# A change to a kernel

A Trainium2 kernel in raw Bass. Each change is traced through the code before it is run; then its result is given, and at the end why.

## The inputs

The reference program's inputs, by name, type and shape:

~~~text
x: float32 [3125, 256]
src: int32 [50000]
dst: int32 [50000]
edge_type_16: int32 [50000]
edge_type_8: int32 [50000]
edge_weight: float32 [50000]
node_type_4: int32 [3125]
L0_gnn_task_embedding: float32 [256]
L0_gnn_edge_emb: float32 [16, 256]
L0_gnn_msg_W: float32 [256, 256]
L0_gnn_msg_b: float32 [256]
L0_gnn_att_W1: float32 [1024, 256]
L0_gnn_att_b1: float32 [256]
L0_gnn_att_W2: float32 [256, 1]
L0_gnn_att_b2: float32 [1]
L0_gnn_edge_scale: float32 []
L0_gnn_ma_W1: float32 [256, 512]
L0_gnn_ma_b1: float32 [512]
L0_gnn_ma_W2: float32 [512, 512]
L0_gnn_ma_b2: float32 [512]
L0_gnn_up_W1: float32 [512, 256]
L0_gnn_up_b1: float32 [256]
L0_gnn_up_W2: float32 [256, 256]
L0_gnn_up_b2: float32 [256]
L0_gnn_ua_W1: float32 [256, 512]
L0_gnn_ua_b1: float32 [512]
L0_gnn_ua_W2: float32 [512, 512]
L0_gnn_ua_b2: float32 [512]
L0_gnn_ln_g: float32 [256]
L0_gnn_ln_b: float32 [256]
L1_gnn_k_linears: float32 [4, 256, 256]
L1_gnn_q_linears: float32 [4, 256, 256]
L1_gnn_v_linears: float32 [4, 256, 256]
L1_gnn_a_linears: float32 [4, 256, 256]
L1_gnn_relation_att: float32 [8, 4, 64, 64]
L1_gnn_relation_msg: float32 [8, 4, 64, 64]
L1_gnn_relation_pri: float32 [8, 4]
L1_gnn_skip: float32 [4]
L2_gnn_W: float32 [8, 256, 64]
L2_gnn_a: float32 [8, 128]
L2_gnn_Wo: float32 [512, 256]
L2_gnn_bo: float32 [256]
L3_gnn_weight: float32 [8, 8192]
~~~

## The kernel

This version passes the check below. Parts that the changes do not touch are left out, as marked.

~~~python
from contextlib import ExitStack
import concourse.bass as bass
from concourse import mybir
F32 = mybir.dt.float32
I32 = mybir.dt.int32
BF16 = mybir.dt.bfloat16
U16 = mybir.dt.uint16
ALU = mybir.AluOpType
ACT = mybir.ActivationFunctionType
AX_X = mybir.AxisListType.X
P = 128
N = 3125
NT = -(-N // P)
NP = NT * P
FULL = (NT - 1) * P
D = 256
KD = D // P
E = 50000
ET = 16
NR = 8
NTY = 4
H1, DK = 4, 64
H2, HID = 8, 64
W2 = H2 * HID
NB, SUB = 8, 32
MH = 4
G2, GW2 = H2 // MH, MH * (1 + HID)
LANES = 8
HALVES = 2
TURN = LANES * HALVES
NCH = -(-(-(-(E + NT * (P - 1)) // P)) // TURN) * TURN
# ... lines 32 to 34 left out
R_SRC, R_REL, R_DST, R_TYPE, R_W, R_KEY = range(6)
GRP_T = 8
GRP_H = 4
# ... lines 38 to 42 left out
class At:
    def __init__(self, i, phase, halves, lane, lanes):
        self.i, self.phase, self.half, self.lane = i, phase, phase % halves, lane
        self.item = i * (lanes * halves) + (phase * lanes + lane)
        self.back = phase // halves
    def turns(self, per, plus):
        return self.i * per + (self.back * per + plus)
class Steps:
    def __init__(self, b, name, lanes, halves=1, skewed=False, last_first=False):
        self.last_first = last_first
        if lanes == TL:
            before, b.node_steps = b.node_steps, self
            self.lane = before.lane if before else [b.sem(f"node_lane{j}") for j in range(lanes)]
            self.base = before.base + before.n * (NT // TL) + 1 if before else 0
        else:
            self.lane, self.base = [b.sem(f"{name}_lane{j}") for j in range(lanes)], 0
        self.halves, self.list, self.n, self.ticks, self.skewed = halves, [], 0, b.ticks, skewed
    def add(self, engine, run, after=None, apart=False, side=False, early=False):
# ... lines 61 to 77 left out
    def queue(self, name, eng, i, phases=(0, 1, -1)):
# ... lines 79 to 99 left out
class Build:
    def __init__(self, nc, ins, out, ctx):
        self.nc, self.ins, self.out, self.ctx = nc, ins, out, ctx
        sb = self.sb
        self.ticks, self.node_steps = self.sem("ticks"), None
        self.arrived = [[self.sem(f"rows{h}{j}") for j in range(LANES)] for h in range(HALVES)]
        self.past = 0
        self.stored, self.stores = [self.sem(f"stored{j}") for j in range(TL)], 16
        self.s_met = self.sem("records_on_chip")
        self.weighted, self.summed, self.added = (self.sem(f"sum_{n}") for n in ("weighted", "summed", "added"))
        self.met = sb("met", [P, NCH, REC], I32)
        self.tile_of = sb("tile_of", [1, NCH], I32)
        self.xs = sb("xs", [P, NT, D])
        self.iota = sb("iota", [P, P])
        self.iota_b = sb("iota_b", [P, P], BF16)
        self.ident = sb("ident", [P, P])
        self.ident_b = sb("ident_b", [P, P], BF16)
        self.ones = sb("ones", [P, P])
        self.eps, self.part_f, self.part_type = sb("eps", [P, 1]), sb("part_f", [P, 1]), sb("part_type", [P, 1])
        self.ps = self.ctx.enter_context(nc.psum_tensor("ps", [P, 8, BANK], F32))
    def sb(self, name, shape, dt=F32, ctx=None):
        return (ctx or self.ctx).enter_context(self.nc.sbuf_tensor(name, shape, dt))
    def sem(self, name):
        return self.ctx.enter_context(self.nc.semaphore(name))
    def dram(self, name, shape, dt=F32):
        return self.nc.dram_tensor(name, shape, dt, kind="Internal").ap()
# ... lines 126 to 138 left out
def on_all(v, parts=P):
# ... lines 140 to 143 left out
    for dst, src in pairs:
        eng.dma_start(dst, src, allow_slow_non_contiguous=True).then_inc(sem, 16)
# ... lines 146 to 148 left out
BLK = 16
N_BLK = -(-RC // BLK)
class Ranks:
    def __init__(self, b, ctx):
        sb = lambda n, s, d=F32: b.sb(n, s, d, ctx)
        self.ctx = ctx
        self.rec, self.dst_f = sb("rec", [P, RC, REC], I32), sb("dst_f", [P, RC])
        self.hi = sb("hi_hot", [P, RC, NT], BF16)
        self.lo_hot, self.lo_b = sb("lo_hot", [P, 2, BLK, P], BF16), sb("lo_b", [P, RC], BF16)
        self.before, self.above = sb("before_p", [P, P], BF16), sb("above", [P, P])
        self.part_f, self.total = b.part_f, sb("total", [P, NT])
        self.chunk_f = sb("chunk_f", [NT, NCH])
        self.lo_dram = b.dram("lo_rows", [RC, P], BF16)
        self.dst_dram = b.dram("dst_rows", [RC, P], U16)
    def open_places(self, b, spare):
        sb = lambda n, s, d=F32: b.sb(n, s, d, self.ctx)
        self.rows = sb("rows", [P, RC], I32)
        self.turn = sb("turn", [P, 2, BLK, 2, NT], BF16)
        flat, at = spare.rearrange("p a n -> p (a n)"), 2 * BLK * 2 * NT
# ... lines 168 to 171 left out
        self.lo_t, self.lo_row, self.dst_row = (t.rearrange("p (h c q) -> p h c q", h=2, c=BLK) for t in
                                                (pairs[0], pairs[1], pairs[2].bitcast(U16)))
# ... lines 174 to 178 left out
def lo_one_hots(e, b, r, blk):
    n, c0 = columns_of(blk), blk * BLK
    return e.tensor_tensor(r.lo_hot[:, blk % 2, 0:n, :], b.iota_b[:, :].unsqueeze(1).to_broadcast([P, n, P]),
                           r.lo_b[:, c0:c0 + n].unsqueeze(2).to_broadcast([P, n, P]), ALU.is_equal)
def sort_edges(b, r, load_more):
    nc, ins, ps = b.nc, b.ins, b.ps
    dst_loaded, rest_loaded, dve, made, pool = (b.sem(n) for n in ("dst_loaded", "edge_loaded", "edge_dve", "edge_made", "edge_pool"))
    hot_made, hot_used, counted, placed, starts = (b.sem(n) for n in ("h_hot_made", "h_hot_used", "h_counted", "h_placed", "h_starts"))
    filled, rows_turned, rows_kept, turn_in = b.sem("tails_filled"), b.sem("rows_turned"), b.sem("rows_kept"), b.sem("turn_in")
    with ExitStack() as own, nc.Block() as block:
        sb = lambda n, s, d=F32: b.sb(n, s, d, own)
# ... lines 190 to 205 left out
        def _(e):
            e.wait_ge(filled, 1)
            for name in ("dst", "src", "edge_type_8", "edge_type_16", "edge_weight"):
                flat = ins[name]
# ... lines 210 to 243 left out
        def _(e):
# ... lines 245 to 272 left out
            e.tensor_scalar(hi_i[:, :], raw["dst"][:, :], 7, None, ALU.arith_shift_right)
            step(e.tensor_scalar(lo_i[:, :], raw["dst"][:, :], P - 1, None, ALU.bitwise_and))
# ... lines 275 to 277 left out
            e.tensor_copy(r.dst_f[:, :], raw["dst"][:, :])
# ... lines 279 to 292 left out
            H = ps[:, 4, 0:BLK * NT].rearrange("d (j t) -> d t j", j=BLK)
            e.wait_ge(counted, 1)
            step(e.tensor_copy(held[:, :, :], H))
            flat = lambda t: t[:, :, :].rearrange("d t j -> d (t j)")
# ... lines 297 to 341 left out
class Ranking:
    def __init__(self, b, r):
        self.b, self.r = b, r
        sem = lambda n: b.sem(f"rank_{n}")
        self.row_in = [sem("row_in0"), sem("row_in1")]
        self.lo_t_made, self.lo_hot_made = sem("lo_t_made"), sem("lo_hot_made")
        self.high, self.low, self.looked, self.moved = sem("high"), sem("low"), sem("looked"), sem("moved")
        self.ranked, self.multiplied, self.chosen = sem("ranked"), sem("multiplied"), sem("chosen")
        self.index, self.rows_made = sem("index"), sem("rows_made")
        self.scattered = [sem(f"scattered{k}") for k in range(4)]
        self.tiles = sem("tiles")
        self.chunk_f, self.reached = r.chunk_f, r.reached
    def sync(self, e):
        r = self.r
        for blk in range(N_BLK):
            n, c0 = columns_of(blk), blk * BLK
# ... lines 358 to 395 left out
    def vector(self, e):
        b, r = self.b, self.r
        def choose(blk):
            n, c0, h = columns_of(blk), blk * BLK, blk % 2
# ... lines 400 to 427 left out
        for blk in range(N_BLK):
            n, c0, h = columns_of(blk), blk * BLK, blk % 2
# ... lines 430 to 482 left out
def node_pass(b, steps, before={}, after={}):
# ... lines 484 to 502 left out
def norm_steps(b, steps, src, dst, stat, apart=False):
# ... lines 504 to 510 left out
    nc, ins, ps = b.nc, b.ins, b.ps
    steps = Steps(b, "film", 1)
    ld = b.sem("film_loaded")
    sb = lambda n, s, d=F32: b.sb(n, s, d, own)
# ... lines 515 to 523 left out
    S = lambda f: (lambda e, at: f(e))
# ... lines 525 to 604 left out
def turn_tile(b, steps, xt, x_t, engine="scalar"):
# ... lines 606 to 615 left out
class SlotRows:
    def __init__(self, b, own):
        self.b = b
        self.dst, self.kind = b.dram("slot_rows", [NCH, P], BF16), b.dram("type_rows", [NCH, P], BF16)
        self.kept_rows = [b.sb(n, [CP, CG, P], BF16, own) for n in ("slot_rows_sb", "type_rows_sb")]
        self.turned, self.kept, self.stored = (b.sem(f"slots_{n}") for n in ("turned", "kept", "stored"))
# ... lines 622 to 634 left out
        for n, (dram, kept) in enumerate(((self.dst, self.kept_rows[0]), (self.kind, self.kept_rows[1]))):
# ... lines 636 to 638 left out
class Messages:
    RING = LANES * HALVES
# ... lines 641 to 643 left out
    def __init__(self, b, own, acc, table, parts, w, slot_rows):
        sem, sb = (lambda n: b.sem(f"edge0_{n}")), (lambda n, s, d=F32: b.sb(f"{n}0", s, d, own))
        self.b, self.acc, self.table, self.parts, self.w, self.slot_rows = b, acc, table, parts, w, slot_rows
        self.arrived = [s for half in b.arrived for s in half]
        self.before = b.past
        b.past += -(-NCH // self.RING)
        self.rows = sb("rows_in", [P, self.RING, 2 * D + ET])
        self.dst_row, self.type_row = sb("dst_row", [P, 2, GRP_T, P], BF16), sb("type_row", [3 * ET, 2, GRP_T, P], BF16)
        self.hot_t, self.kind_t = sb("hot_t", [P, 2, GRP_T, P], BF16), sb("kind_t", [3 * ET, 2, GRP_T, P], BF16)
        self.z, self.hot_w = sb("z", [P, 3, 2, D]), sb("hot_w", [P, self.AHEAD, P])
        self.dots, self.bend, self.weight = (sb(n, [P, 3, GRP_H]) for n in ("dots", "bend", "weight"))
        self.row_in = [sem("row_in0"), sem("row_in1")]
        self.hot_t_made, self.fetched, self.joined, self.active = sem("hot_t_made"), sem("fetched"), sem("joined"), sem("active")
        self.dotted, self.scaled, self.turned, self.kinds = sem("dotted"), sem("scaled"), sem("turned"), sem("kinds")
        self.weighted, self.summed, self.added = b.weighted, b.summed, b.added
# ... lines 659 to 672 left out
    def scalar(self, e):
        b, w = self.b, self.w
        for t in range(self.PAIRS + 2):
# ... lines 676 to 689 left out
            for n in (2 * (t - 2), 2 * (t - 2) + 1):
                if n >= self.AHEAD:
                    e.wait_ge(self.summed, n - self.AHEAD + 1)
# ... lines 693 to 696 left out
    def tensor(self, e):
        b, w = self.b, self.w
        regs, at = [e.alloc_register(f"edge0_t{j}") for j in range(8)], []
        def fetch(p):
            nonlocal at
            if p >= len(self.FETCH):
                e.wait_ge(self.joined, p - len(self.FETCH) + 1)
            for n in (2 * p, 2 * p + 1):
                if n % GRP_T == 0:
                    e.wait_ge(self.hot_t_made, 2 * (n // GRP_T + 1))
                    e.load(regs, b.tile_of[0:1, n:n + GRP_T])
                    at = [e.snap(r, min_val=0, max_val=NT - 1) for r in regs]
                half, k = n // GRP_T % 2, n % GRP_T
                out = b.ps[:, self.FETCH[p % 2], n % 2 * D:(n % 2 + 1) * D]
                row = b.tile(self.parts, at[k])
                for m in range(3):
                    e.matmul(out, self.hot_t[:, half, k, :], row[:, m * D:(m + 1) * D], start=(m == 0), stop=False)
                last = e.matmul(out, self.kind_t[:, half, k, :], w.ce3[:, :], start=False, stop=True)
            last.then_inc(self.fetched, 1)
        fetch(0)
        for t in range(self.PAIRS + 3):
# ... lines 718 to 729 left out
            for n in (2 * (t - 3), 2 * (t - 3) + 1):
# ... lines 731 to 735 left out
                e.matmul(b.ps[:, 4 + n % 4, 0:D + ET], self.hot_w[:, n % self.AHEAD, :],
                         self.rows[:, n % self.RING, D:2 * D + ET], start=True, stop=True).then_inc(self.summed, 1)
    def vector(self, e):
        b, w = self.b, self.w
        regs, at = [e.alloc_register(f"edge0_v{j}") for j in range(8)], []
        def turned_hots(g):
            e.wait_ge(self.row_in[g % 2], 32 * (g // 2 + 1))
            if g >= 2:
                e.wait_ge(self.fetched, (g - 1) * GRP_T // 2)
                e.wait_ge(self.turned, (g - 1) * GRP_T // GRP_H)
            e.tensor_scalar(self.hot_t[:, g % 2, :, :], self.dst_row[:, g % 2, :, :], b.part_f[:, :], None, ALU.is_equal
                            ).then_inc(self.hot_t_made, 1)
            e.tensor_scalar(self.kind_t[:, g % 2, :, :], self.type_row[:, g % 2, :, :], b.part_type[0:3 * ET, :], None, ALU.is_equal
                            ).then_inc(self.hot_t_made, 1)
        def add(n):
# ... lines 751 to 754 left out
            e.wait_ge(self.summed, n + 1)
# ... lines 756 to 761 left out
        for t in range(self.PAIRS + 4):
            if t % 4 == 1 and t // 4 + 1 < NCH // GRP_T:
                turned_hots(t // 4 + 1)
            if t < self.PAIRS:
                for n in (2 * t, 2 * t + 1):
                    e.wait_ge(self.arrived[n % self.RING], 16 * (self.before + n // self.RING + 1))
                e.wait_ge(self.fetched, t + 1)
# ... lines 769 to 773 left out
            if t % 2 and t < self.PAIRS:
# ... lines 775 to 777 left out
                e.tensor_tensor(self.rows[:, s:s + GRP_H, 2 * D:2 * D + ET], b.iota[:, 0:ET].unsqueeze(1).to_broadcast([P, GRP_H, ET]),
                                kind.to_broadcast([P, GRP_H, ET]), ALU.is_equal).then_inc(self.kinds, 1)
# ... lines 780 to 793 left out
    def launch(self):
        with self.b.nc.Block() as block:
            block.gpsimd(self.gpsimd)
            block.sync(self.sync)
            block.scalar(self.scalar)
            block.vector(self.vector)
            block.tensor(self.tensor)
def layer0(b):
    nc, ins = b.nc, b.ins
    with ExitStack() as ctx:
        sb = lambda n, s, d=F32, c=ctx: b.sb(n, s, d, c)
# ... lines 805 to 819 left out
        table = b.dram("table0", [NP, 2 * D])
# ... lines 821 to 854 left out
        acc = sb("acc0", [P, NT, D + ET])
# ... lines 856 to 922 left out
RING = 36
WIN = 16
NW = NCH // WIN
assert NW * WIN == NCH and CG * CP == NCH and RING % 2 == 0
class Segments:
    def __init__(self, b, ctx, slot_rows):
        sb = lambda n, s, d=F32: b.sb(n, s, d, ctx)
        self.seams, self.whole, self.through = (sb(n, [H2, NCH], BF16) for n in ("seams", "whole", "through"))
        self.opens = sb("opens", [H2, NW])
        self.masks = {h: b.dram(f"masks{h}", [NCH * h, 4 * P], BF16) for h in (H1, H2)}
        self.dst_rows = slot_rows.dst
        self.ends = b.dram("chunk_ends", [3, NCH])
        shared = [s for half in b.arrived for s in half]
        self.arrived = shared + [b.sem(f"slot{k}") for k in range(len(shared), RING)]
        self.before = [b.past] * len(shared) + [0] * (RING - len(shared))
        self.uses = [len(range(k, 2 * NCH, RING)) for k in range(len(shared))]
        b.past = [b.past + n for n in self.uses]
        self.passes, self.sems = 0, {}
        self.b = b
        self.turned, self.kept, self.stored, self.back = (b.sem(f"segments_{n}") for n in ("turned", "kept", "stored", "back"))
    def tensor(self, e, b):
        for bank, word in ((4, R_KEY), (5, R_DST)):
            for g in range(CG):
                last = e.transpose(b.ps[0:CP, bank, g * P:(g + 1) * P],
                                   b.met[:, g * CP:(g + 1) * CP, word].bitcast(F32), b.ident[:, :])
        last.then_inc(self.turned, 1)
    def sem(self, name):
        if name not in self.sems:
            self.sems[name] = self.b.sem(f"attend_{name}")
        return self.sems[name]
    def open_tables(self, b, own):
        sb = lambda n, s, d=F32: b.sb(n, s, d, own)
# ... lines 955 to 957 left out
        self.first, self.last, self.local_f = (sb(f"seg_{k}", [H2, NCH]) for k in ("first", "last", "open"))
    def vector(self, e, b):
        kept, n = self.kept, [0]
        key, segs, same = self.key, self.segs, self.same
        def step(last, wait=True):
# ... lines 963 to 980 left out
        e.wait_ge(self.back, 16 * 3)
# ... lines 982 to 988 left out
    def sync(self, e):
        e.wait_ge(self.kept, 3)
        flat = self.segs[:, :, :, :].rearrange("p g m q -> p g (m q)")
# ... lines 992 to 995 left out
        for h, dram in self.masks.items():
            rows = dram.rearrange("(g p h) f -> h p g f", g=CG, h=h)
            for k in range(h):
                e.dma_start(rows[k], flat).then_inc(self.stored, 16)
                n += 1
        e.wait_ge(self.stored, 16 * n)
        e.dma_start(self.first[:, :], on_all(self.ends[0], H2)).then_inc(self.back, 16)
        e.dma_start(self.last[:, :], on_all(self.ends[1], H2)).then_inc(self.back, 16)
        e.dma_start(self.local_f[:, :], on_all(self.ends[2], H2)).then_inc(self.back, 16)
        e.wait_ge(self.back, 48)
class Attend:
    def __init__(self, b, seg, own, name, heads, acc, table, word, stride, parts, lent=0):
        sb = lambda n, s, d=F32: b.sb(f"{name}_{n}", s, d, own)
        sem = seg.sem
        self.b, self.seg, self.heads, self.acc, self.table, self.word = b, seg, heads, acc, table, word
        self.parts, self.rows_n = parts, WIN * heads
        self.c0, self.w0, self.g0 = seg.passes * NCH, seg.passes * NW, seg.passes * NCH // GRP_T
        seg.passes += 1
        R, H = self.rows_n, heads
# ... lines 1015 to 1021 stand in the diff
        self.run, self.most, self.most_1, self.most_2 = (sb(n, [R, P]) for n in ("run", "most", "most_1", "most_2"))
        self.k1, self.of_head, self.to_rows = sb("k1", [R, WIN]), sb("of_head", [R, H]), sb("to_rows", [H, R])
        self.k1_t = sb("k1_t", [WIN, WIN, H])
        self.ends_in, self.picked, self.edge = sb("ends_in", [R, 2, WIN]), sb("picked", [R, 2, WIN]), sb("edge", [R, 2])
        self.carry = sb("carry", [H, 2, WIN + 1])
        self.onto, self.lead, self.past, self.tail = (sb(n, [H, WIN]) for n in ("onto", "lead", "past", "tail"))
        self.last_in, self.first_last = sb("last_in", [H, WIN]), sb("first_last", [H, 2, WIN])
# ... lines 1029 to 1035 stand in the diff
        self.chain, self.exped, self.kept_r = sem("chain"), sem("exped"), sem("kept_r")
        self.hot_made, self.weighed, self.weighed_v = sem("hot_made"), sem("weighed"), sem("weighed_v")
        self.summed, self.added, self.rescaled = sem("summed"), sem("added"), sem("rescaled")
        self.prep = b.sem(f"{name}_constants")
    STEPS = ("run", "most", "ends_in", "open", "carry", "onto", "lead", "past", "tail", "last_in", "through", "first",
             "picked", "edge", "most_1", "most_2", "fall", "below", "diag")
    def chained(self, w, name):
        return (self.w0 + w) * len(self.STEPS) + self.STEPS.index(name) + 1
    def here(self, n):
        return 16 * (self.seg.before[self.slot(n)] + (self.c0 + n) // RING + 1)
    def slot(self, n):
        return (self.c0 + n) % RING
    def rows(self, s, n=1):
        own = RING - self.lent
        part, at = (self.own_rows[:, :, :], s) if s < own else (self.lent_rows, s - own)
        return part[:, at:at + n, :]
    def row(self, n, a, z):
        return self.rows(self.slot(n))[:, :, a:z].rearrange("p a b -> p (a b)")
    def pieces(self, w):
        out, k = [], 0
        while k < WIN:
            s = self.slot(w * WIN + k)
            end = RING - self.lent if s < RING - self.lent else RING
# ... lines 1059 to 1062 left out
    def gpsimd(self, e):
        b = self.b
        for n in range(NCH):
            if n >= RING and n % 2 == 0:
                e.wait_ge(self.summed, self.c0 + n - RING + 2)
            self.lend(e, n)
# ... lines 1069 to 1076 stand in the diff
            if w >= 2:
                e.wait_ge(self.chain, self.chained(w - 2, "most_2"))
            r0 = w * WIN * H
            e.dma_start(self.mask[:, w % 2, :, :].rearrange("r m q -> r (m q)"),
                        seg.masks[H][r0:r0 + WIN * H, :]).then_inc(self.mask_in[w % 2], 16)
            for g in range(w * WIN // GRP_T, (w + 1) * WIN // GRP_T):
                if g >= 2:
                    e.wait_ge(self.hot_t_made, self.g0 + g - 1)
                e.dma_start(self.dst_row[:, g % 2, :, :].rearrange("p c q -> p (c q)"),
                            on_all(seg.dst_rows[g * GRP_T:(g + 1) * GRP_T, :].rearrange("c q -> (c q)"))).then_inc(self.row_in[g % 2], 16)
    def constants_vector(self, e):
        b, H, R = self.b, self.heads, self.rows_n
# ... lines 1089 to 1092 left out
        e.tensor_copy(self.k1_t[:, :, :], b.ident[0:WIN, 0:WIN].unsqueeze(2).to_broadcast([WIN, WIN, H])).then_inc(self.prep, 1)
        e.wait_ge(self.prep, 2)
        e.tensor_copy(self.of_head[:, :], b.ps[0:R, self.SMALL, 0:H])
        e.tensor_copy(self.k1[:, :], b.ps[0:R, self.SMALL, 32:32 + WIN]).then_inc(self.prep, 1)
        e.wait_ge(self.prep, 3)
    def constants_tensor(self, e):
        b, H, R = self.b, self.heads, self.rows_n
        e.wait_ge(self.prep, 1)
        e.matmul(b.ps[0:R, self.SMALL, 0:H], self.to_rows[:, :], b.ident[0:H, 0:H], start=True, stop=True)
        e.matmul(b.ps[0:R, self.SMALL, 32:32 + WIN], self.k1_t[:, :, :].rearrange("a k j -> a (k j)"), b.ident[0:WIN, 0:WIN],
                 start=True, stop=True).then_inc(self.prep, 1)
        e.wait_ge(self.prep, 3)
    def slots(self, e, regs, n):
        e.load(regs, self.b.tile_of[0:1, n:n + len(regs)])
        return [e.snap(r, min_val=0, max_val=NT - 1) for r in regs]
    def vector(self, e):
        b, seg, H, R = self.b, self.seg, self.heads, self.rows_n
        regs = [e.alloc_register(f"{self.name}_v{j}") for j in range(8)]
        at = {}
# ... lines 1112 to 1127 stand in the diff
            tile = b.tile(self.acc, at["slots"][n % 8])
            if n % WIN == 0:
                w = n // WIN
                e.wait_ge(self.scale_out, self.w0 + w + 1)
                if n:
                    e.wait_ge(self.added, self.c0 + n)
                self.rescale(e, tile, b.ps[:, self.SMALL, 128:128 + H]).then_inc(self.rescaled, 1)
                e.wait_ge(self.rescaled, self.w0 + w + 1)
            e.wait_ge(self.summed, self.c0 + n + 1)
            if n % WIN:
                e.wait_ge(self.added, self.c0 + n)
            self.add_up(e, tile, n).then_inc(self.added, 1)
        def chain(w, i, late):
# ... lines 1141 to 1153 left out
                step("run", e.tensor_tensor_scan(self.run[:, :], mask(0), b.ps[0:R, self.TURN, 0:P], -BIG, ALU.add, ALU.max))
# ... lines 1155 to 1204 left out
            if at == (15, True):
# ... lines 1206 to 1208 left out
                step("below", e.tensor_tensor(self.below[:, :], self.score[:, :], b.ps[:, self.BACK, 0:R], ALU.subtract))
        def scale_in(w):
            e.wait_ge(self.kept_r, self.w0 + w + 1)
            e.tensor_scalar(self.diag[:, :], b.ident[0:H, 0:H], self.keep_r[:, :], None, ALU.mult).then_inc(self.chain, 1)
        turned_hot(0)
        for w in range(NW + 1):
# ... lines 1215 to 1222 stand in the diff
                if n >= 0 and i == 0:
                    scale_in(w - 1)
                if n >= 2:
                    add(n - 2)
                if w < NW:
                    if i == 1:
                        turned_hot(w * WIN // GRP_T + 1)
# ... lines 1230 to 1232 left out
                if i == 13 and w + 1 < NW:
                    turned_hot((w + 1) * WIN // GRP_T)
        add(NCH - 2)
# ... lines 1236 to 1241 stand in the diff
                if n >= 0:
# ... lines 1243 to 1248 stand in the diff
                    e.wait_ge(self.chain, self.chained(w, "below"))
                    for k, m, s in self.pieces(w):
                        last = e.activation(self.weights(s, m), self.scores_of(self.below, k, m), ACT.Exp)
                    last.then_inc(self.exped, 1)
    def tensor(self, e):
        b, H, R = self.b, self.heads, self.rows_n
# ... lines 1255 to 1260 stand in the diff
                e.wait_ge(self.hot_made, (self.c0 + n) // GRP_H + 1)
            self.wait_weighed_v(e, n)
            if n >= 2:
                e.wait_ge(self.added, self.c0 + n - 1)
            self.sum_up(e, n, self.hot[:, n // GRP_H % 2, n % GRP_H, :]).then_inc(self.summed, 1)
        def chain(w, i):
            small = b.ps[:, self.SMALL, :]
            flat = lambda t: t[:, :, :].rearrange("r a k -> r (a k)")
            if i == 8:
                e.wait_ge(self.scored, self.scored_by(w))
                e.transpose(b.ps[0:R, self.TURN, 0:P], self.score[:, :], b.ident[:, :]).then_inc(self.turned, 1)
            if i == 10:
                e.wait_ge(self.chain, self.chained(w, "ends_in"))
                e.matmul(small[0:H, 0:2 * WIN], self.of_head[:, :], flat(self.ends_in), start=True, stop=True).then_inc(self.ends_out, 1)
            if i == 13:
                e.wait_ge(self.chain, self.chained(w, "first"))
                e.matmul(small[0:R, 64:64 + 2 * WIN], self.to_rows[:, :], flat(self.first_last), start=True, stop=True).then_inc(self.spread, 1)
            if i == 14:
                e.wait_ge(self.chain, self.chained(w, "most_2"))
                e.transpose(b.ps[:, self.BACK, 0:R], self.most_2[:, :], b.ident[0:R, 0:R]).then_inc(self.turned_back, 1)
        def scale_up(w):
            small = b.ps[:, self.SMALL, :]
# ... lines 1283 to 1286 left out
            e.matmul(small[:, 128:128 + H], self.other[0:1, :], b.ones[0:1, 0:H], start=False, stop=True).then_inc(self.scale_out, 1)
        def fetch_pair(w, j):
# ... lines 1289 to 1301 stand in the diff
                    fetch_pair(w + 1, 0)
                if w < NW:
# ... lines 1304 to 1306 left out
        total(NCH - 1)
    def launch(self, also_sync=None, done_sync=None, before_vector=None):
        with self.b.nc.Block() as block:
            block.gpsimd(self.gpsimd)
            @block.sync
            def _(e):
                if also_sync:
                    also_sync(e)
                self.sync(e)
                if done_sync:
                    done_sync(e)
            block.scalar(self.scalar)
            block.vector(lambda e: ((before_vector(e) if before_vector else None), self.vector(e)))
# ... lines 1320 to 1342 stand in the diff
        return (w + 1) * (WIN // 2)
    def weights(self, s, m):
# ... lines 1345 to 1347 left out
    def fetch(self, e, n, hot_t, tile):
        pair = n // 2
        if n % 2 == 0:
            e.wait_ge(self.hot_t_made, (self.c0 + n) // GRP_T + 1)
            if pair >= 2:
                e.wait_ge(self.product, pair - 1)
        out = self.b.ps[:, pair % 2, n % 2 * D:(n % 2 + 1) * D]
        row = self.b.tile(self.parts, tile)
        for k in range(3):
            last = e.matmul(out, hot_t, row[:, k * D:(k + 1) * D], start=(k == 0), stop=(k == 2))
        if n % 2:
            last.then_inc(self.fetched, 1)
    def score_vector(self, e, w, j):
# ... lines 1361 to 1363 left out
        for m in (n, n + 1):
            e.wait_ge(self.seg.arrived[self.slot(m)], self.here(m))
        if pair >= 2:
            e.wait_ge(self.scored, pair - 1)
        e.wait_ge(self.fetched, self.fetched_by(n + 2))
# ... lines 1369 to 1385 left out
    def sum_up(self, e, n, hot):
        return e.matmul(self.b.ps[:, 2 + n % 2, 0:D + H1], hot, self.row(n, D, 2 * D + H1), start=True, stop=True)
    def add_up(self, e, tile, n):
        return e.tensor_tensor(tile, tile, self.b.ps[:, 2 + n % 2, 0:D + H1], ALU.add)
    def rescale(self, e, tile, scale):
        e.tensor_tensor(tile[:, D:D + H1], tile[:, D:D + H1], scale, ALU.mult)
        value = tile[:, 0:D].rearrange("p (h f) -> p h f", h=H1)
# ... lines 1393 to 1401 stand in the diff
    def scored_by(self, w):
        return w + 1
    def weights(self, s, m):
        return self.rows(s, m).rearrange("p s (g x) -> p s g x", g=G2)[:, :, :, 0:MH]
    def scores_of(self, t, k, m):
        return t[:, k * H2:(k + m) * H2].rearrange("p (s g h) -> p s g h", g=G2, h=MH)
    def fetch(self, e, n, hot_t, tile):
        if n % 2 == 0:
            e.wait_ge(self.hot_t_made, (self.c0 + n) // GRP_T + 1)
            if n % WIN == 0 and n:
                e.wait_ge(self.product, n // WIN)
        row = self.b.tile(self.parts, tile)
        k = n % WIN
        for p in range(3):
            last = e.matmul(self.b.ps[:, 0, k * H2:(k + 1) * H2], hot_t, row[:, p * H2:(p + 1) * H2], start=(p == 0), stop=(p == 2))
        if n % 2:
            last.then_inc(self.fetched, 1)
    def score_vector(self, e, w, j):
        for m in (w * WIN + 2 * j, w * WIN + 2 * j + 1):
            e.wait_ge(self.seg.arrived[self.slot(m)], self.here(m))
        if j < WIN // 2 - 1:
            return
        e.wait_ge(self.fetched, self.fetched_by((w + 1) * WIN))
# ... lines 1425 to 1432 left out
    def weigh_vector(self, e, n):
# ... lines 1434 to 1437 left out
        e.tensor_tensor(value, value, row[:, 0:MH].unsqueeze(2).to_broadcast([P, MH, HID]), ALU.mult).then_inc(self.weighed_v, 1)
# ... lines 1439 to 1452 left out
        at = 2 + 2 * (n % 2)
# ... lines 1454 to 1460 left out
def split_table(b, own, name, src, heads):
    parts = b.sb(f"{name}_parts", [P, NT, 3 * heads], BF16, own)
    split = b.sem(f"{name}_split")
# ... lines 1464 to 1476 left out
    first, per = seen
# ... lines 1478 to 1481 left out
        engine = ("scalar", "vector")[n % 2]
        def evacuate(e, at, o=o, g=g, engine=engine):
# ... lines 1484 to 1508 left out
def layer1(b, w2, seg):
    nc, ins = b.nc, b.ins
    with ExitStack() as ctx:
        sb = lambda n, s, d=F32, c=ctx: b.sb(n, s, d, c)
        types = sb("types", [P, NT, P], BF16)
        q_parts = sb("q_parts", [P, NT, 3 * D], BF16)
        table = b.dram("table1", [NR * NP, 2 * D])
# ... lines 1516 to 1601 left out
        acc = sb("acc1", [P, NT, D + H1])
# ... lines 1603 to 1605 left out
        with ExitStack() as own:
            attend = Attend1(b, seg, own, acc, table, q_parts)
# ... lines 1608 to 1639 left out
class Layer2:
    def __init__(self, b, ctx):
        sb = lambda n, s, d=F32: b.sb(n, s, d, ctx)
        self.dst_score = sb("dst_score", [P, NT, H2])
        self.table = b.dram("table2", [NP, G2 * GW2])
        self.wo, self.bo = sb("wo", [P, W2 // P, D]), sb("bo", [1, D])
        self.wh, self.loaded = sb("wh", [P, KD, H2, HID]), b.sem("l2_loaded")
        self.pairs = [(self.wh[:, k, :, :], b.ins["L2_gnn_W"][:, k * P:(k + 1) * P, :].rearrange("h p o -> p h o")) for k in range(KD)]
        self.pairs += [(self.wo[:, :, :], in_blocks(b.ins["L2_gnn_Wo"])), (self.bo[:, :], row(b.ins["L2_gnn_bo"]))]
def tables2(b, own, steps, w):
    sbo = lambda n, s, d=F32: b.sb(n, s, d, own)
    wa, a_all = sbo("wa2", [P, KD, 2, H2]), sbo("a_all", [P, H2, 2, HID])
    part, prep, a_loaded = sbo("part", [P, H2, HID]), b.sem("l2_prep"), b.sem("l2_a_loaded")
# ... lines 1653 to 1685 left out
    steps.add("scalar", lambda e, at: e.copy(st[:, at.lane, :, MH:GW2], b.ps[:, at.lane, :].rearrange("p (g f) -> p g f", g=G2)))
    def store(e, at):
        e.dma_start(w.table[bass.ds(at.item * P, P), :], st[:, at.lane, :, :].rearrange("p g x -> p (g x)")).then_inc(stored[at.lane], 16)
    steps.add("sync", store, side=True)
    return {"sync": load_a, "vector": score_weights, "tensor": lambda e: e.wait_ge(prep, 4 * KD)}, {"sync": b.wait_stores}
def layer2(b, w2, w3, seg):
    nc, ins = b.nc, b.ins
    dst_score, table, wo, bo = w2.dst_score, w2.table, w2.wo, w2.bo
    with ExitStack() as ctx:
        sb = lambda n, s, d=F32, c=ctx: b.sb(n, s, d, c)
        acc = sb("acc2", [P, NT, G2 * GW2])
# ... lines 1697 to 1703 stand in the diff
            y, low, stat = sbo("y3", [P, TL, D]), sbo("low3", [P, TL, D]), sbo("stat3", [P, TL, 10])
            steps = Steps(b, "post2", TL, skewed=True)
            rows2 = lambda at: b.tile(acc, at.item).rearrange("p (g x) -> p g x", g=G2)
            sums = lambda at: rows2(at)[:, :, MH:GW2].rearrange("p g (h f) -> p g h f", h=MH)
            normalise_steps(b, steps, H2, sums, lambda at: rows2(at)[:, :, 0:MH], den, an,
# ... lines 1709 to 1734 left out
class Layer3:
    def __init__(self, b, ctx):
        self.b, self.loaded, self.zeroed = b, b.sem("l3_loaded"), b.sem("l3_zeroed")
        self.w_rel = b.sb("w_rel", [P, KD, NR, P], F32, ctx)
        self.table = b.dram("table3", [NR * NP, D])
    def zero(self, e):
        e.memset(self.w_rel[:, :, :, :], 0.0).then_inc(self.zeroed, 1)
    def load(self, e):
        per = P // SUB
        weight = self.b.ins["L3_gnn_weight"].rearrange("r (b i o) -> b i r o", b=NB, i=SUB)
        e.wait_ge(self.zeroed, 1)
        n = load_all(e, self.loaded, [(self.w_rel[(n % per) * SUB:(n % per + 1) * SUB, n // per, :, (n % per) * SUB:(n % per + 1) * SUB],
                                       weight[n]) for n in range(NB)])
        e.wait_ge(self.loaded, n)
class Relations:
    RING = LANES * HALVES
    BANKS = 8
    def __init__(self, b, own, acc, table):
        sem, sb = (lambda n: b.sem(f"sum3_{n}")), (lambda n, s, d=F32: b.sb(n, s, d, own))
        self.b, self.acc, self.table = b, acc, table
        self.arrived = [s for half in b.arrived for s in half]
        self.before = b.past
        self.rows = sb("rows_in3", [P, self.RING, D])
        self.hot, self.hot_w = sb("hot3", [P, 2, GRP_H, P]), sb("hot_w3", [P, GRP_H, P])
        self.hot_made = sem("hot_made")
        self.weighted, self.summed, self.added, self.c0 = b.weighted, b.summed, b.added, NCH
        self.opened = sem("opened")
    def gpsimd(self, e):
        for n in range(NCH):
            if n >= self.RING and n % GRP_H == 0:
                e.wait_ge(self.summed, self.c0 + n - self.RING + GRP_H)
            e.indirect_dma_start(self.rows[:, n % self.RING, :], None, self.table,
                                 bass.IndirectOffsetOnAxis(ap=self.b.met[:, n, R_REL:R_REL + 1], axis=0)
                                 ).then_inc(self.arrived[n % self.RING], 16)
    def scalar(self, e):
        b = self.b
        for n in range(NCH):
            if n % GRP_H == 0:
                e.wait_ge(self.hot_made, n // GRP_H + 1)
            if n >= GRP_H:
                e.wait_ge(self.summed, self.c0 + n - GRP_H + 1)
            e.mul(self.hot_w[:, n % GRP_H, :], self.hot[:, n // GRP_H % 2, n % GRP_H, :],
                  b.met[:, n, R_W:R_W + 1].bitcast(F32)).then_inc(self.weighted, 1)
    def tensor(self, e):
        b = self.b
        for n in range(NCH):
            e.wait_ge(self.weighted, self.c0 + n + 1)
            e.wait_ge(self.arrived[n % self.RING], 16 * (self.before[n % self.RING] + n // self.RING + 1))
            if n >= self.BANKS:
                e.wait_ge(self.added, self.c0 + n - self.BANKS + 1)
            e.matmul(b.ps[:, n % self.BANKS, 0:D], self.hot_w[:, n % GRP_H, :], self.rows[:, n % self.RING, :],
                     start=True, stop=True).then_inc(self.summed, 1)
    def vector(self, e):
        b, lag = self.b, GRP_H
        regs, at = [e.alloc_register(f"sum3_v{j}") for j in range(8)], []
        e.memset(self.acc[:, :, :], 0.0).then_inc(self.opened, 1)
        for n in range(NCH + 2 * lag):
            if n < NCH and n % GRP_H == 0:
                g = n // GRP_H
                if g >= 2:
                    e.wait_ge(self.weighted, self.c0 + (g - 1) * GRP_H)
                dst = b.met[:, n:n + GRP_H, R_DST:R_DST + 1].bitcast(F32)
                e.tensor_tensor(self.hot[:, g % 2, :, :], b.iota[:, :].unsqueeze(1).to_broadcast([P, GRP_H, P]),
                                dst.to_broadcast([P, GRP_H, P]), ALU.is_equal).then_inc(self.hot_made, 1)
# ... lines 1799 to 1806 left out
            else:
                e.wait_ge(self.added, self.c0 + m)
            e.wait_ge(self.summed, self.c0 + m + 1)
            tile = b.tile(self.acc, at[m % 8])
            e.tensor_tensor(tile, tile, b.ps[:, m % self.BANKS, 0:D], ALU.add).then_inc(self.added, 1)
    def launch(self):
        with self.b.nc.Block() as block:
            block.gpsimd(self.gpsimd)
            block.scalar(self.scalar)
            block.vector(self.vector)
            block.tensor(self.tensor)
def layer3(b, w3):
    nc, ins = b.nc, b.ins
    with ExitStack() as ctx:
        sb = lambda n, s, d=F32, c=ctx: b.sb(n, s, d, c)
        acc = sb("acc3", [P, NT, D])
        with ExitStack() as own:
            Relations(b, own, acc, w3.table).launch()
        with ExitStack() as own:
# ... lines 1826 to 1829 left out
            def store(e):
                for lane in steps.lane:
                    e.wait_ge(lane, steps.base + steps.n * (NT // TL) + 1)
                e.dma_start(b.out[0:FULL, :].rearrange("(t p) f -> p t f", p=P), b.xs[:, 0:NT - 1, :]).then_inc(stored, 16)
                e.dma_start(b.out[FULL:N, :], b.xs[0:N - FULL, NT - 1, :]).then_inc(stored, 16)
                e.wait_ge(stored, 32)
            node_pass(b, steps, after={"sync": store})
def graph_layers(nc, ins, out):
    with ExitStack() as ctx:
# ... lines 1839 to 1842 left out
        seg, w2 = Segments(b, ctx, slot_rows), Layer2(b, ctx)
        layer1(b, w2, seg)
        w3 = Layer3(b, ctx)
# ... lines 1846 to 1856 left out
def kernel(**inputs):
# ... lines 1858 to 1862 left out
    for name in _INS:
# ... lines 1864 to 1867 left out
        ins[name] = nc.dram_tensor(f"in_{name}", a.shape, mybir.dt.from_np(a.dtype), kind="ExternalInput").ap()
# ... lines 1869 to 1871 left out
~~~

## The check

Each version is built for the chip and then run in the instruction-level simulator with its race detector on. The run must end, and the outputs must be finite and agree with the reference within bounds. A version can fail by a data race, a semaphore race, a deadlock, NaN or inf, wrong values, a read of memory that it has not written, or a refusal by the build. The simulator fills memory that was never written with NaN and refuses most reads of bytes that still belong to an earlier tile. The race detector takes semaphore waits and drains, with what follows from them, as order. Queue order serves between TensorE's matmuls and transposes, except in the row-tile case below; on another engine it does not order a compute instruction's write after an earlier compute instruction's read, whatever the distance. It also counts as data races, when nothing orders them, two engines on one PSUM bank and 32-partition quadrant, reads included; two matmuls from different row tiles of one tiling mode into one bank and quadrant; and two Pool instructions in which different Q7 cores both read or both write the same 16 partitions, the cores being counted from each operand's start partition. A wait on an engine's compute instruction covers its earlier compute instructions. Most reads of SBUF or PSUM bytes last written under another tensor's name are refused, padding included.

## Change 1, to the kernel above

~~~diff
--- before.py
+++ after.py
@@ -1015,7 +1015,10 @@
         self.width = table.shape[1]
         self.own_rows, self.lent_rows = sb("rows", [P, RING - lent, stride]), None
         self.lent, self.stride = lent, stride
-        self.dst_row, self.hot_t = sb("dst_row", [P, 2, GRP_T, P], BF16), sb("hot_t", [P, 2, GRP_T, P], BF16)
+        self.kept_xs, self.away, self.back = b.dram(f"{name}_kept_rows", [P, NT * D]), b.sem(f"{name}_away"), b.sem(f"{name}_back")
+        flat = b.xs[:, :, :].rearrange("p t f -> p (t f)")
+        self.lent_rows = flat[:, 0:self.lent * self.stride].rearrange("p (s f) -> p s f", s=self.lent)
+        self.dst_row, self.hot_t = sb("dst_row", [P, 2, GRP_T, P], BF16), sb("hot_t", [P, 4, GRP_T, P], BF16)
         self.hot = sb("hot", [P, 2, GRP_H, P])
         self.mask = sb("mask", [R, 2, 4, P], BF16)
         self.score, self.below = sb("score", [P, R]), sb("below", [P, R])
@@ -1029,7 +1032,7 @@
         self.fall, self.keep_r, self.diag = sb("fall", [H, 1]), sb("keep_r", [H, 1]), sb("diag", [H, H])
         self.open_hot, self.other = sb("open_hot", [H, P]), sb("other", [H, P])
         self.row_in, self.mask_in = [sem("row_in0"), sem("row_in1")], [sem("mask_in0"), sem("mask_in1")]
-        self.hot_t_made, self.fetched = sem("hot_t_made"), sem("fetched")
+        self.hot_t_made, self.fetched, self.hot_out = sem("hot_t_made"), sem("fetched"), sem("hot_out")
         self.scored, self.product = b.sem(f"{name}_scored"), b.sem(f"{name}_product")
         self.turned, self.ends_out, self.spread, self.turned_back, self.scale_out = (
             sem(n) for n in ("turned", "ends_out", "spread", "turned_back", "scale_out"))
@@ -1069,8 +1072,18 @@
             e.indirect_dma_start(self.row(n, 0, self.width), None, self.table,
                                  bass.IndirectOffsetOnAxis(ap=b.met[:, n, self.word:self.word + 1], axis=0)
                                  ).then_inc(self.seg.arrived[self.slot(n)], 16)
+    def put_away(self, e):
+        e.dma_start(self.kept_xs, self.b.xs[:, :, :].rearrange("p t f -> p (t f)")).then_inc(self.away, 16)
     def lend(self, e, n):
-        return None
+        if n == RING - self.lent:
+            e.wait_ge(self.away, 16)
+    def bring_back(self, e):
+        last = max(n for n in range(NCH) if self.slot(n) >= RING - self.lent)
+        e.wait_ge(self.summed, self.c0 + last + 1)
+        e.dma_start(self.b.xs[:, :, :].rearrange("p t f -> p (t f)"), self.kept_xs).then_inc(self.back, 16)
+        e.wait_ge(self.back, 16)
+    def unturned(self):
+        return self.b.ps[:, self.HOT, 0:GRP_H * P // 2].bitcast(BF16).rearrange("p (c q) -> p c q", c=GRP_H)
     def sync(self, e):
         seg, H = self.seg, self.heads
         for w in range(NW):
@@ -1112,16 +1125,10 @@
         self.constants_vector(e)
         def turned_hot(g):
             e.wait_ge(self.row_in[g % 2], 16 * ((self.g0 + g) // 2 + 1))
-            if g >= 2:
-                e.wait_ge(self.fetched, self.fetched_by((g - 1) * GRP_T))
-            e.tensor_scalar(self.hot_t[:, g % 2, :, :], self.dst_row[:, g % 2, :, :], b.part_f[:, :], None, ALU.is_equal
+            if g >= 4:
+                e.wait_ge(self.hot_out, (self.c0 + (g - 3) * GRP_T) // GRP_H)
+            e.tensor_scalar(self.hot_t[:, g % 4, :, :], self.dst_row[:, g % 2, :, :], b.part_f[:, :], None, ALU.is_equal
                             ).then_inc(self.hot_t_made, 1)
-        def hot_rows(g):
-            if g >= 2:
-                e.wait_ge(self.summed, self.c0 + (g - 1) * GRP_H)
-            dst = b.met[:, g * GRP_H:(g + 1) * GRP_H, R_DST:R_DST + 1].bitcast(F32)
-            e.tensor_tensor(self.hot[:, g % 2, :, :], b.iota[:, :].unsqueeze(1).to_broadcast([P, GRP_H, P]),
-                            dst.to_broadcast([P, GRP_H, P]), ALU.is_equal).then_inc(self.hot_made, 1)
         def add(n):
             if n % 8 == 0:
                 at["slots"] = self.slots(e, regs, n)
@@ -1215,8 +1222,6 @@
             for i in range(WIN):
                 n = WIN * (w - 1) + i
                 if n >= 0:
-                    if n % GRP_H == 0:
-                        hot_rows(n // GRP_H)
                     self.weigh_vector(e, n)
                 if w < NW:
                     chain(w, i, False)
@@ -1236,6 +1241,11 @@
         add(NCH - 1)
     def scalar(self, e):
         H = self.heads
+        def hot_rows(g):
+            if g >= 2:
+                e.wait_ge(self.summed, self.c0 + (g - 1) * GRP_H)
+            e.wait_ge(self.hot_out, self.c0 // GRP_H + g + 1)
+            e.copy(self.hot[:, g % 2, :, :], self.unturned()).then_inc(self.hot_made, 1)
         for w in range(NW + 1):
             for i in range(WIN):
                 n = WIN * (w - 1) + i
@@ -1243,6 +1253,8 @@
                     if i == 0:
                         e.wait_ge(self.exped, self.w0 + w)
                     self.weigh_scalar(e, n)
+                if n % GRP_H == 2 and 0 <= n // GRP_H + 1 < NCH // GRP_H:
+                    hot_rows(n // GRP_H + 1)
                 if w < NW and i == 15:
                     e.wait_ge(self.chain, self.chained(w, "fall"))
                     e.activation(self.keep_r[:, :], self.fall[:, :], ACT.Exp, scale=-1.0).then_inc(self.kept_r, 1)
@@ -1255,6 +1267,12 @@
         regs = [e.alloc_register(f"{self.name}_t{j}") for j in range(8)]
         self.at = {}
         self.constants_tensor(e)
+        def turn_hot(g):
+            e.wait_ge(self.hot_made, self.c0 // GRP_H + g)
+            for k in range(GRP_H):
+                n = g * GRP_H + k
+                last = e.transpose(self.unturned()[:, k, :], self.hot_t[:, n // GRP_T % 4, n % GRP_T, :], b.ident_b[:, :])
+            last.then_inc(self.hot_out, 1)
         def total(n):
             e.wait_ge(self.weighed, self.c0 + n + 1)
             if n % GRP_H == 0:
@@ -1289,13 +1307,15 @@
             for m in (w * WIN + 2 * j, w * WIN + 2 * j + 1):
                 if m % 8 == 0:
                     self.at = self.slots(e, regs, m)
-                self.fetch(e, m, self.hot_t[:, m // GRP_T % 2, m % GRP_T, :], self.at[m % 8])
+                self.fetch(e, m, self.hot_t[:, m // GRP_T % 4, m % GRP_T, :], self.at[m % 8])
         fetch_pair(0, 0)
         for w in range(NW + 1):
             for i in range(WIN):
                 n = WIN * (w - 1) + i
                 if n >= 1:
                     total(n - 1)
+                if n % GRP_H == 1 and 0 <= n // GRP_H + 1 < NCH // GRP_H:
+                    turn_hot(n // GRP_H + 1)
                 if w < NW and i < 7:
                     fetch_pair(w, i + 1)
                 if i == 15 and w + 1 < NW:
@@ -1320,23 +1340,10 @@
             block.tensor(self.tensor)
 class Attend1(Attend):
     name = "a1"
-    TURN, SMALL, BACK = 4, 5, 6
+    TURN, SMALL, BACK, HOT = 4, 5, 6, 7
     def __init__(self, b, seg, own, acc, table, q_parts):
         super().__init__(b, seg, own, self.name, H1, acc, table, R_REL, 2 * D + H1, q_parts, lent=12)
         self.prod = b.sb("a1_prod", [P, 2, 2, D], F32, own)
-        self.kept_xs, self.away, self.back = b.dram("kept_rows", [P, NT * D]), b.sem("a1_away"), b.sem("a1_back")
-        flat = b.xs[:, :, :].rearrange("p t f -> p (t f)")
-        self.lent_rows = flat[:, 0:self.lent * self.stride].rearrange("p (s f) -> p s f", s=self.lent)
-    def put_away(self, e):
-        e.dma_start(self.kept_xs, self.b.xs[:, :, :].rearrange("p t f -> p (t f)")).then_inc(self.away, 16)
-    def lend(self, e, n):
-        if n == RING - self.lent:
-            e.wait_ge(self.away, 16)
-    def bring_back(self, e):
-        last = max(n for n in range(NCH) if self.slot(n) >= RING - self.lent)
-        e.wait_ge(self.summed, self.c0 + last + 1)
-        e.dma_start(self.b.xs[:, :, :].rearrange("p t f -> p (t f)"), self.kept_xs).then_inc(self.back, 16)
-        e.wait_ge(self.back, 16)
     def fetched_by(self, n):
         return (self.c0 + n) // 2
     def scored_by(self, w):
@@ -1393,9 +1400,9 @@
         return e.tensor_tensor(value, value, scale.unsqueeze(2).to_broadcast([P, H1, DK]), ALU.mult)
 class Attend2(Attend):
     name = "a2"
-    TURN, SMALL, BACK = 6, 7, 1
+    TURN, SMALL, BACK, HOT = 6, 7, 6, 1
     def __init__(self, b, seg, own, acc, table, parts):
-        super().__init__(b, seg, own, self.name, H2, acc, table, R_SRC, G2 * GW2, parts)
+        super().__init__(b, seg, own, self.name, H2, acc, table, R_SRC, G2 * GW2, parts, lent=12)
         self.total = b.sb("a2_total", [P, WIN * H2], F32, own)
     def fetched_by(self, n):
         return (self.c0 + n) // 2
@@ -1697,7 +1704,7 @@
         with ExitStack() as own:
             parts, split = split_table(b, own, "a2", dst_score, H2)
             attend = Attend2(b, seg, own, acc, table, parts)
-            attend.launch(w3.load, before_vector=lambda e: (w3.zero(e), split(e, attend.hot[:, :, :, :])))
+            attend.launch(lambda e: (attend.put_away(e), w3.load(e)), attend.bring_back, before_vector=lambda e: (w3.zero(e), split(e, attend.hot[:, :, :, :])))
         with ExitStack() as own:
             sbo = lambda n, s, d=F32: b.sb(n, s, d, own)
             den, an, an_t = sbo("den2", [P, TL, 2, H2 // MH, MH]), sbo("an2", [P, TL, W2]), sbo("an_t2", [P, TL, W2])
~~~

### Trace

1. Hunks in order.
- Attend init: `kept_xs`, `away`, `back`, `lent_rows` move into the base class; `hot_t` goes from 2 to 4 groups.
- Semaphores: adds `hot_out`, shared across passes through `seg.sem`.
- Base class: `put_away`, `lend`, `bring_back` and `unturned` (PSUM bank `HOT` read as bf16).
- Vector: `turned_hot` uses ring 4 and waits on `hot_out`; `hot_rows` is removed.
- Scalar: a new `hot_rows` copies PSUM to `hot`.
- Tensor: a new `turn_hot` does four transposes into bank `HOT`; the fetch index is taken modulo 4.
- Attend1: HOT = 7, its lending methods removed. Attend2: BACK 1→6, HOT = 1, `lent=12`.
- layer2: launch gains `put_away` and `bring_back` on sync.

2. Constants. NT = 25 and E = 50000. (50000 + 25·127)/128 rounds up to 416, already a multiple of 16, so NCH = 416 and NW = 26. RING = 36. Attend1 takes `seg.passes` 0, so c0 = 0; Attend2 takes passes 1, so c0 = 416.

3. Is `hot_t` overwritten too early? `turned_hot(g)` for g = 4 waits `hot_out` ≥ c0/4 + 2, meaning hot groups 0 and 1 (chunks 0..7) are turned. That is exactly ring slot 0's old content. The fetch matmuls of those chunks precede the transposes on TensorE, and a wait on the later transposes covers them. For g = 5 it waits for 4 hot groups, chunks 0..15, which include slot 1's old content, chunks 8..15. The ring of 4 holds.

4. Do the first and last hot groups exist? On tensor, w = 0, i = 13 gives n = -3, n % 4 = 1, n // 4 + 1 = 0, so `turn_hot(0)`. On scalar, i = 14 gives n = -2, so `hot_rows(0)`. The last is n = 409 on tensor (group 103) and n = 410 on scalar; 103 < 104, while n = 413 asks for 104 and is excluded. 104 groups are made per pass, which keeps `hot_made` aligned at c0/4 = 104 for pass 1.

5. Can tensor and scalar deadlock? `turn_hot(m+1)` at n = 4m+1 waits `hot_made` ≥ c0/4 + m+1, made by scalar at n = 4m-2. Scalar's `hot_rows(m+1)` at n = 4m+2 waits `summed` ≥ c0 + 4m, which tensor supplies with `total(4m-1)` at n = 4m, before that turn. Vector's `turned_hot(2w+2)` at i = 13 needs hot groups through 4w-3, turned at w, i = 1. No cycle shows in the printed lines.

6. Is `hot` safe? `split(e, attend.hot[:, :, :, :])` uses it as scratch on vector, while the writer is now scalar. Vector's later `hot_t_made` covers the split; tensor waits on it in `fetch`, and scalar waits on `hot_out`. Reuse of each half waits `summed` ≥ c0 + (g-1)·4. The removed vector `hot_rows` carried only that same `summed` wait, and `add` keeps its own.

7. Operands and values of the transposes. Input and output are bf16; the Trainium skill's PSUM page says transposes write the input dtype, and that pairs in unit-step, aligned, even runs land at their own addresses. Each block is 128 bf16 at a 256-byte offset. Four blocks take 1 KiB of one bank. ScalarE may read any dtype from PSUM. `hot_t` [node, edge] transposes to [edge, node], what the old comparison against iota made.

8. Does bank `HOT` collide? Attend1 uses 0–1 to fetch, 2–3 to sum and 4, 5, 6; bank 7 is free. Attend2 uses 0 to fetch, sums from 2 + 2·(n % 2), plus 6 and 7; bank 1 is vacated. Scalar reads after `hot_out`, and the next transposes wait for `hot_made`.

9. Does BACK sharing bank 6 with TURN collide in Attend2? The `run` scan reads TURN; the BACK transpose waits on the later vector step `most_2`. The `below` read is at (15, True) of window w. The next TURN write waits `scored` for w+1, which vector increments only when that window's last pair is scored, later on its queue, so its increment covers `below`. Other chain readers are left out; the printed lines give no collision.

10. Lent size in Attend2: stride 2·4·65 = 520, and 12·520 = 6240 elements, within 25·256 = 6400. `own_rows` falls by 24960 bytes per partition and `hot_t` grows by 4096, so space shrinks there. Attend1 grows by only 4096 bytes; its total cannot be formed.

11. When are the lent rows first written? `row(n)` goes through `slot(n)`, and `rows` picks `lent_rows` for s ≥ 36-12 = 24. In Attend1 slot(n) = n % 36, so slot 24 is first reached at n = 24, exactly where `if n == RING - self.lent` waits for `away`. In Attend2 slot(n) = (416+n) % 36; 416 = 11·36 + 20, so slot(0) = 20 and slot(4) = 24. Chunks 4..15 therefore gather into `lent_rows`, which is `xs`, and the only `away` wait comes at n = 24, when slot(24) = 8 is an own row.

12. Does another line order chunk 4 after `put_away`? The gpsimd loop before n = 4 has `if n >= RING`, inactive, and `self.lend(e, n)`, which does nothing. The indirect DMA for n = 4 then writes `xs` elements 0..519 of each partition. On sync, `put_away` starts a DMA reading all of `xs` into `kept_xs`, its only completion being `away`. Both start in the same Block on different engines, with nothing between them. The Trainium skill's DMA page states that only a completion semaphore orders one DMA after another. So these accesses are unordered, and the saved copy may hold gathered rows that `bring_back` later restores as node features.

13. `bring_back` takes the last n whose slot is ≥ 24, waits for `summed` there, then restores; that end is computed through `slot` and is right in both passes.

14. Weighing. The faulty wait index is the one printed failure: in Attend2, gathers n = 4..15 write `xs` while the `put_away` read is unordered with them. It is independent of schedule as an ordering fact. Wrong values could follow, but the race would be reported first. Attend1 should run clean before it. The forecast is a data race in layer 2.

Verdict before the run: it fails with a data race (chance of passing: 4 in 100).

### Result

The version failed with a data race.

~~~text
RaceCondition: Single-core race (core 0)
WRITE(xs) without proper synchronization with prior op READ(xs) that updates a2_away to 16, but this WRITE only waited on a2_away >= 0. Both are SDMA packets (numbered per (queue, engine) ring, over the whole run, in the order their producers registered them): prior is packets on HWDGE queue of SP (qSPDynamicHW) engines 0,1,2,3,4,5,6,7,8,9,10,11,12,13,14,15 (#435 on engine 0); current is packets on SWDGE queue 0 (qPoolDynamic) engines 0,1,2,3,4,5,6,7,8,9,10,11,12,13,14,15 (#1228 on engine 0): different DMA queues, and nothing but a waited semaphore orders packets across queues. Remedy: wait th [cut]
Prior Instruction I-55958 :  SP DMACopy out=[dt.float32@a2_kept_rows_set:[[6400, 128], [1, 6400]]] in=[dt.float32@xs_set:[[6400, 128], [1, 6400]]] queue=qSPDynamicHW mode=Copy oob_is_err=True cce_op=AluOpType.bypass single_packet=False ant_dge_precooked=True  update:S[a2_away]+=16
Current Instruction I-54531 :  PL DMACopy out=[dt.float32@xs_set:[[6400, 128], [1, 520]]] in=[dt.float32@table2_set:[[520, 3200], [1, 520]], dt.int32@met_set+32:[[3328, 128], [1, 1]], R[Pool_last_index_54529]] queue=qPoolDynamic mode=Copy oob_is_err=True cce_op=AluOpType.bypass single_packet=False ant_dge_precooked=False  update:S[slot24]+=16
~~~

## Trying a fix

Steps 11 and 12 found it: the `a2_away` read is the SP DMA; the Pool gather from `table2`, 520 elements wide, signalling `slot24`, is chunk 4, with `a2_away` waited only to 0. The repair must key `lend` to the first chunk whose slot is lent.

~~~diff
--- before.py
+++ after.py
@@ -1076,5 +1076,5 @@
         e.dma_start(self.kept_xs, self.b.xs[:, :, :].rearrange("p t f -> p (t f)")).then_inc(self.away, 16)
     def lend(self, e, n):
-        if n == RING - self.lent:
+        if n == min(k for k in range(RING) if self.slot(k) >= RING - self.lent):
             e.wait_ge(self.away, 16)
     def bring_back(self, e):
~~~

The minimum is 24 in `Attend1`, as before, and 4 in `Attend2`, so Pool waits for `away` before its first write into `xs`; later gathers follow on Pool. `put_away` depends on no gather, so no deadlock arises. No space or count changes. `bring_back` already goes through `slot`, and its read of `kept_xs` follows `away` through `summed`. The remaining risk is a hidden fault later in layer 2, in left-out lines that use the lent rows or banks 1 and 6. Chance of passing: 88 in 100.

The patched version passed the check.

The pass confirms that `lend` now waits before the first gather into `xs`; the patched version was not run on a chip. The patch cures the fault by ordering that write after the saving read. In Attend2, chunks 16 to 23, whose slots 0 to 7 are own rows, now also queue behind the wait.

## Why change 1 failed

The deciding rule is that only a waited semaphore orders packets across DMA queues. It is in the message, and the Trainium skill's DMA page agrees.

In the kernel before the change Attend2 lent nothing, and Attend1 has `c0` 0, so there chunk number and slot agree until the ring first wraps.

A chip could save gathered rows as node features (not run).

The trace in hindsight. Steps 11 and 12 decided it, and they hold. Recounted: 416 = 11·36 + 20, `slot(24)` = 440 - 432 = 8, and 12·520 = 6240 of 6400.

Step 9 partly rested on left-out chain readers, and said so; step 10 left Attend1's space total open. The failing run built, which settles the space. The patched version keeps those banks, so the run found no collision in bank 6. The trace named no second fault, and the passing run showed none.

To carry over. When some ring slots lie in the bytes of another buffer and one wait guards their first use, compute the chunk that first reaches such a slot in every pass, with that pass's own starting offset. The wait must come no later than that chunk's write.
